# A change to a kernel

A Trainium2 kernel in raw Bass. Each change is traced through the code before it is run; then its result is given, and at the end why.

## The inputs

From the reference program:

~~~python
kernel_name = 'mk_rec_standalone_d1_rec_r8_21c91a'
~~~

The reference program's inputs, by name, type and shape:

~~~text
r_dense: float32 [512, 13]
r_sparse_idx: int32 [512, 26]
L0_rec_emb_tables: float32 [26, 12500, 64]
L0_rec_dw1: float32 [13, 64]
L0_rec_db1: float32 [64]
L0_rec_dw2: float32 [64, 64]
L0_rec_db2: float32 [64]
L0_rec_ow1: float32 [2079, 512]
L0_rec_ob1: float32 [512]
L0_rec_ow2: float32 [512, 256]
L0_rec_ob2: float32 [256]
L0_rec_ow3: float32 [256, 128]
L0_rec_ob3: float32 [128]
L0_rec_ow4: float32 [128, 1]
L0_rec_ob4: float32 [1]
~~~

## The kernel

This version passes the check below.

~~~python
from contextlib import ExitStack
import concourse.bass as bass
from concourse import mybir
B = 512
NF = 26
V = 12500
D = 64
ND = 13
NE = NF + 1
H1, H2, H3 = 512, 256, 128
P = 128
TILES = B // P
FIELD_CHUNKS = NF // 2
QUAD = 32
SLOTS = 7
QUAD_SLOTS = [6, 6, 7, 7]
PLACES = 4 * SLOTS
DENSE_PLACE = SLOTS - 1
IDLE_PLACE = 2 * SLOTS - 1
SPARSE_PLACES = [SLOTS * q + s for q in range(4) for s in range(QUAD_SLOTS[q])]
ONES_ROW = PLACES
CHUNKS = FIELD_CHUNKS + SLOTS
W_GROUP = 2
W_GROUPS = CHUNKS // W_GROUP
EVEN = (FIELD_CHUNKS + 1) // 2
ODD = FIELD_CHUNKS // 2
BANK_FROM = [0, 72, P]
AHEAD = 5
LAYER2_AT = {9: (0, 1), 11: (2,)}
LAG = 2
FIRST, LAST = 0, TILES - 1
PAIR_STEPS = [(0,), (1, 2, 3), (4, 5, 6)]
PARTS = len(PAIR_STEPS)
Z1_STEPS = [(0, 1), (1, 2), (2, 4)]
STEPS = len(Z1_STEPS)
LAYER2_STEPS = [[(0, 0)], [(0, 1), (1, 0), (1, 1)], [(0, 2), (0, 3), (1, 2), (1, 3)]]
DENSE_X, DENSE_W1, DENSE_W2, DENSE_B1, DENSE_B2 = 0, B, B + D, B + 2 * D, B + 2 * D + 1
DENSE_COLS = B + 2 * D + 2
IDENT, OW2, OW3 = 0, P, P + 4 * H2
OW4 = OW3 + 2 * H3
OB2, OB3, OB4 = OW4 + 1, OW4 + 3, OW4 + 4
SMALL_COLS = OW4 + 5
F32 = mybir.dt.float32
I32 = mybir.dt.int32
ACT = mybir.ActivationFunctionType
ALU = mybir.AluOpType
def build(nc, idx, tables, dense_pack, small_pack, w1, out):
    with ExitStack() as ctx:
        def sb(name, shape, dt=F32):
            return ctx.enter_context(nc.sbuf_tensor(name, shape, dt))
        def ps(name, shape):
            return ctx.enter_context(nc.psum_tensor(name, shape, F32))
        def sem(name):
            return ctx.enter_context(nc.semaphore(name))
        idx_raw = sb("idx_raw", [P, TILES, NF], I32)
        idx_wrap = sb("idx_wrap", [P, TILES, NF], I32)
        idx_pos = sb("idx_pos", [P, TILES, NF], I32)
        table_base = sb("table_base", [P, TILES, NF], I32)
        rows = sb("rows", [P, TILES, NF], I32)
        gathered = sb("gathered", [P, NF, D])
        dense_sb = sb("dense_sb", [D, DENSE_COLS])
        small = sb("small", [P, SMALL_COLS])
        dense_h = sb("dense_h", [D, B])
        dense_emb = sb("dense_emb", [D, B])
        w = sb("w", [P, CHUNKS, H1])
        emb = sb("emb", [P, P, PLACES])
        pairs = sb("pairs", [P, SLOTS, P])
        z1 = sb("z1", [P, H1])
        z1t = sb("z1t", [P, H1 // P, P])
        z2t = sb("z2t", [P, H2 // P, P])
        z3t = sb("z3t", [P, P])
        y = sb("y", [1, B])
        ident = small[:, IDENT:IDENT + P]
        ow2 = small[:, OW2:OW2 + 4 * H2].rearrange("p (k n) -> p k n", k=4)
        ow3 = small[:, OW3:OW3 + 2 * H3].rearrange("p (k n) -> p k n", k=2)
        ow4 = small[:, OW4:OW4 + 1]
        turned = [ps(f"turned{i}", [P, 512]) for i in range(2)]
        acc = ps("acc", [P, H1])
        inter = [ps(f"inter{i}", [P, 512]) for i in range(2)]
        bank_a, bank_b, bank_c = (ps(f"bank_{x}", [P, 512]) for x in "abc")
        dense_mm1, dense_mm2 = bank_a[0:D, :], bank_b[0:D, :]
        z1_turned = [bank_a[:, 0:P], bank_b[:, 0:P], bank_c[:, 0:2 * P]]
        z2_ps = [bank_a[:, 0:P], bank_b[:, 0:P]]
        z3_ps = inter[0][:, 0:P]
        y_ps = inter[1][0:1, 0:P]
        idx_in = sem("idx_in")
        later_idx_in = sem("later_idx_in")
        base_made = sem("base_made")
        idx_step = sem("idx_step")
        rows_ready = sem("rows_ready")
        rows_done = sem("rows_done")
        dense_in = sem("dense_in")
        small_in = sem("small_in")
        w_in = [sem(f"w_in{i}") for i in range(W_GROUPS)]
        dense_mm = sem("dense_mm")
        dense_act = sem("dense_act")
        ones_set = sem("ones_set")
        chunk_in = [sem(f"chunk_in{c}") for c in range(FIELD_CHUNKS)]
        chunk_free = sem("chunk_free")
        even_kept = sem("even_kept")
        odd_kept = sem("odd_kept")
        pe_went_on = sem("pe_went_on")
        dense_placed = sem("dense_placed")
        inter_done = sem("inter_done")
        moved_act = sem("moved_act")
        moved_dve = sem("moved_dve")
        acc_done = sem("acc_done")
        z1_done = sem("z1_done")
        z1_turn = sem("z1_turn")
        z1t_done = sem("z1t_done")
        z2_mm = sem("z2_mm")
        z2_act = sem("z2_act")
        z2_dve = sem("z2_dve")
        z3_mm = sem("z3_mm")
        z3_act = sem("z3_act")
        y_mm = sem("y_mm")
        y_done = sem("y_done")
        y_out = sem("y_out")
        block = ctx.enter_context(nc.Block())
        def place(s):
            return SPARSE_PLACES[s]
        def move(copy, k, quads):
            b0, b1 = BANK_FROM[k:k + 2]
            for j in quads:
                for q in range(4):
                    top = QUAD_SLOTS[q]
                    src = inter[k][QUAD * j:QUAD * j + PLACES, 0:(b1 - b0) // 4 * PLACES] \
                        .rearrange("p (n g) -> p n g", g=PLACES)[:, :, SLOTS * q:SLOTS * q + top]
                    dst = pairs[QUAD * q:QUAD * q + PLACES, 0:top, b0:b1] \
                        .rearrange("p s (n j) -> p n s j", j=4)[:, :, :, j]
                    last = copy(dst, src)
            return last
        @block.sync
        def _(sp):
            sp.dma_start(idx_raw[:, 0:1, :], idx[:, 0:1, :]).then_inc(idx_in, 16)
            sp.dma_start(idx_raw[:, 1:TILES, :], idx[:, 1:TILES, :]).then_inc(later_idx_in, 16)
            for g in range(W_GROUPS):
                groups = slice(g * W_GROUP, (g + 1) * W_GROUP)
                sp.dma_start(w[:, groups, :], w1[:, groups, :]).then_inc(w_in[g], 16)
            sp.wait_ge(y_done, TILES)
            sp.dma_start(out, y[:]).then_inc(y_out, 16)
            sp.wait_ge(y_out, 16)
        @block.gpsimd
        def _(pool):
            nc.gpsimd.iota(table_base[:], pattern=[[0, TILES], [V, NF]], base=0,
                           channel_multiplier=0).then_inc(base_made, 1)
            for t in range(TILES):
                pool.wait_ge(rows_ready if t == 0 else rows_done, 1)
                if t:
                    pool.wait_ge(chunk_free, (t + 1) * FIELD_CHUNKS)
                    pool.wait_ge(inter_done, 2 * t)
                for s in range(NF):
                    pool.indirect_dma_start(
                        out=gathered[:, s, :], out_offset=None, in_=tables,
                        in_offset=bass.IndirectOffsetOnAxis(ap=rows[:, t, s:s + 1], axis=0),
                    ).then_inc(chunk_in[s // 2], 16)
        @block.tensor
        def _(pe):
            pe.sem_inc(chunk_free, FIELD_CHUNKS)
            pe.wait_ge(dense_in, 16)
            nc.tensor.matmul(dense_mm1, dense_sb[0:ND, DENSE_W1:DENSE_W1 + D],
                             dense_sb[0:ND, DENSE_X:DENSE_X + B], start=True, stop=True).then_inc(dense_mm, 1)
            pe.wait_ge(dense_act, 1)
            nc.tensor.matmul(dense_mm2, dense_sb[:, DENSE_W2:DENSE_W2 + D],
                             dense_h[:], start=True, stop=True).then_inc(dense_mm, 1)
            pe.wait_ge(small_in, 16)
            def kept(t, c, more):
                if c % 2 == 0:
                    pe.wait_ge(even_kept, t * EVEN + c // 2 + more)
                else:
                    pe.wait_ge(odd_kept, t * ODD + c // 2 + more)
            def turn(t, c, first=False):
                pe.wait_ge(chunk_in[c], t * 32 + 32)
                if c >= 2 or not first:
                    kept(t, c, 0)
                nc.tensor.transpose(turned[c % 2][:, 0:P], gathered[:, 2 * c:2 * c + 2, :]
                                    .rearrange("p f d -> p (f d)"), ident).then_inc(chunk_free, 1)
            def field_product(t, c, first=False):
                kept(t, c, 1)
                if first and c % W_GROUP == 0:
                    pe.wait_ge(w_in[c // W_GROUP], 16)
                nc.tensor.matmul(acc[:], emb[:, :, place(2 * c)], w[:, c, :], start=(c == 0), stop=False)
            def interactions(t):
                kept(t, FIELD_CHUNKS - 1, 1)
                kept(t, FIELD_CHUNKS - 2, 1)
                pe.wait_ge(dense_placed, t + 1)
                pe.sem_inc(pe_went_on, 1)
                for k in range(2):
                    for b in range(BANK_FROM[k], BANK_FROM[k + 1]):
                        j, n = b % 4, (b - BANK_FROM[k]) // 4
                        mm = nc.tensor.matmul(inter[k][QUAD * j:QUAD * j + PLACES, n * PLACES:(n + 1) * PLACES],
                                              emb[0:D, b, :], emb[0:D, b, :], start=True, stop=True)
                    mm.then_inc(inter_done, 1)
            def pair_product(t, part, first=False):
                if part == 0:
                    pe.wait_ge(moved_act, t * 2 + 2)
                    pe.wait_ge(moved_dve, t * 2 + 2)
                    if first:
                        for g in range((FIELD_CHUNKS + 1) // W_GROUP, W_GROUPS):
                            pe.wait_ge(w_in[g], 16)
                for slot in PAIR_STEPS[part]:
                    last = slot == SLOTS - 1
                    mm = nc.tensor.matmul(acc[:], pairs[:, slot, :], w[:, FIELD_CHUNKS + slot, :],
                                          start=False, stop=last)
                if last:
                    mm.then_inc(acc_done, 1)
            def z1_to_features(t):
                for step, (k0, k1) in enumerate(Z1_STEPS):
                    pe.wait_ge(z1_done, t * STEPS + step + 1)
                    for k in range(k0, k1):
                        mm = nc.tensor.transpose(z1_turned[step][:, (k - k0) * P:(k - k0 + 1) * P],
                                                 z1[:, k * P:(k + 1) * P], ident)
                    mm.then_inc(z1_turn, 1)
            def layer2(t, steps=range(STEPS)):
                for step in steps:
                    pe.wait_ge(z1t_done, t * STEPS + step + 1)
                    for m, k in LAYER2_STEPS[step]:
                        mm = nc.tensor.matmul(z2_ps[m], ow2[:, k, m * P:(m + 1) * P],
                                              z1t[:, k, :], start=(k == 0), stop=(k == H1 // P - 1))
                        if k == H1 // P - 1:
                            mm.then_inc(z2_mm, 1)
            def layer3(t):
                pe.wait_ge(z2_act, t + 1)
                nc.tensor.matmul(z3_ps, ow3[:, 0, :], z2t[:, 0, :], start=True, stop=False)
                pe.wait_ge(z2_dve, t + 1)
                nc.tensor.matmul(z3_ps, ow3[:, 1, :], z2t[:, 1, :], start=False, stop=True) \
                  .then_inc(z3_mm, 1)
            def layer4(t):
                pe.wait_ge(z3_act, t + 1)
                nc.tensor.matmul(y_ps, ow4, z3t[:], start=True, stop=True).then_inc(y_mm, 1)
            for c in range(AHEAD):
                turn(0, c, first=True)
            for c in range(AHEAD):
                field_product(0, c, first=True)
            def tile(t, first=False, last=False):
                for c in range(AHEAD, FIELD_CHUNKS):
                    turn(t, c)
                    if c - LAG >= AHEAD:
                        field_product(t, c - LAG, first)
                    if last and c in LAYER2_AT:
                        layer2(t - 1, LAYER2_AT[c])
                held = FIELD_CHUNKS - (2 if last else 1)
                for c in range(FIELD_CHUNKS - LAG, held):
                    field_product(t, c, first)
                interactions(t)
                for c in range(held, FIELD_CHUNKS):
                    field_product(t, c, first)
                if not first and not last:
                    layer2(t - 1)
                for part in range(PARTS):
                    if not last:
                        turn(t + 1, part)
                    pair_product(t, part, first)
                if not last:
                    turn(t + 1, PARTS)
                if not first:
                    layer3(t - 1)
                z1_to_features(t)
                if not last:
                    field_product(t + 1, 0)
                    for c in range(PARTS + 1, AHEAD):
                        turn(t + 1, c)
                    field_product(t + 1, 1)
                if not first:
                    layer4(t - 1)
                if not last:
                    for c in range(2, AHEAD):
                        field_product(t + 1, c)
            tile(FIRST, first=True)
            with pe.Fori(FIRST + 1, LAST) as t:
                tile(t)
            tile(LAST, last=True)
            layer2(LAST)
            layer3(LAST)
            layer4(LAST)
        @block.scalar
        def _(act):
            act.dma_start(dense_sb[:], dense_pack).then_inc(dense_in, 16)
            act.dma_start(small[:], small_pack).then_inc(small_in, 16)
            act.wait_ge(dense_in, 16)
            act.wait_ge(dense_mm, 1)
            nc.scalar.activation(dense_h[:], dense_mm1, ACT.Relu,
                                 bias=dense_sb[:, DENSE_B1:DENSE_B1 + 1]).then_inc(dense_act, 1)
            act.wait_ge(dense_mm, 2)
            nc.scalar.activation(dense_emb[:], dense_mm2, ACT.Relu,
                                 bias=dense_sb[:, DENSE_B2:DENSE_B2 + 1]).then_inc(dense_act, 1)
            def keep(t, c):
                bank = turned[c % 2]
                act.wait_ge(chunk_free, t * FIELD_CHUNKS + FIELD_CHUNKS + c + 1)
                nc.scalar.activation(emb[:, :, place(2 * c)], bank[:, 0:P], ACT.Copy)
                nc.scalar.activation(emb[0:D, :, place(2 * c + 1)], bank[D:P, 0:P], ACT.Copy) \
                  .then_inc(even_kept, 1)
            def dense_place(t):
                tile = bass.ds(t * P, P)
                nc.scalar.activation(emb[0:D, :, DENSE_PLACE], dense_emb[:, tile], ACT.Copy)
                nc.scalar.activation(pairs[0:D, SLOTS - 1, :], dense_emb[:, tile], ACT.Copy).then_inc(dense_placed, 1)
            def moves(t):
                for k in range(2):
                    act.wait_ge(inter_done, t * 2 + k + 1)
                    move(lambda dst, src: nc.scalar.activation(dst, src, ACT.Copy), k, (0, 1)) \
                        .then_inc(moved_act, 1)
            def z1_relu(t):
                act.wait_ge(acc_done, t + 1)
                for k0, k1 in Z1_STEPS:
                    nc.scalar.activation(z1[:, k0 * P:k1 * P], acc[:, k0 * P:k1 * P], ACT.Relu).then_inc(z1_done, 1)
            def z2_relu(t):
                act.wait_ge(z2_mm, t * 2 + 1)
                nc.scalar.activation(z2t[:, 0, :], z2_ps[0], ACT.Relu,
                                     bias=small[:, OB2:OB2 + 1]).then_inc(z2_act, 1)
            def z3_relu(t):
                act.wait_ge(z3_mm, t + 1)
                nc.scalar.activation(z3t[:], z3_ps, ACT.Relu,
                                     bias=small[:, OB3:OB3 + 1]).then_inc(z3_act, 1)
            def tile(t, first=False, last=False):
                for c in range(AHEAD + AHEAD % 2, FIELD_CHUNKS, 2):
                    keep(t, c)
                if last:
                    z2_relu(t - 1)
                moves(t)
                if not first and not last:
                    z2_relu(t - 1)
                if not last:
                    for c in range(0, PARTS, 2):
                        keep(t + 1, c)
                z1_relu(t)
                if not first:
                    z3_relu(t - 1)
                if not last:
                    for c in range(PARTS + PARTS % 2, AHEAD, 2):
                        keep(t + 1, c)
                    dense_place(t + 1)
            act.wait_ge(ones_set, 2)
            act.wait_ge(dense_act, 2)
            dense_place(FIRST)
            for c in range(0, AHEAD, 2):
                keep(0, c)
            tile(FIRST, first=True)
            with act.Fori(FIRST + 1, LAST) as t:
                tile(t)
            tile(LAST, last=True)
            z2_relu(LAST)
            z3_relu(LAST)
        @block.vector
        def _(dve):
            dve.wait_ge(idx_in, 16)
            def row_numbers(n, tiles, to, done):
                nc.vector.tensor_scalar(idx_wrap[:, tiles, :], idx_raw[:, tiles, :], 0, V, ALU.is_lt, ALU.mult) \
                  .then_inc(idx_step, 1)
                dve.wait_ge(idx_step, n + 1)
                nc.vector.scalar_tensor_tensor(idx_pos[:, tiles, :], idx_raw[:, tiles, :], -V,
                                               idx_wrap[:, tiles, :], ALU.max, ALU.add).then_inc(idx_step, 1)
                dve.wait_ge(idx_step, n + 2)
                dve.wait_ge(base_made, 1)
                nc.vector.scalar_tensor_tensor(to, idx_pos[:, tiles, :], V - 1, table_base[:, tiles, :],
                                               ALU.min, ALU.add).then_inc(done, 1)
            row_numbers(0, slice(0, 1), rows[:, 0:1, :], rows_ready)
            dve.wait_ge(later_idx_in, 16)
            row_numbers(2, slice(1, TILES), rows[:, 1:TILES, :], rows_done)
            nc.vector.memset(pairs[:], 1.0).then_inc(ones_set, 1)
            nc.vector.memset(emb[:, :, IDLE_PLACE], 0.0).then_inc(ones_set, 1)
            dve.wait_ge(small_in, 16)
            def keep(t, c):
                bank = turned[c % 2]
                dve.wait_ge(chunk_free, t * FIELD_CHUNKS + FIELD_CHUNKS + c + 1)
                nc.vector.tensor_copy(emb[:, :, place(2 * c)], bank[:, 0:P])
                nc.vector.tensor_copy(emb[0:D, :, place(2 * c + 1)], bank[D:P, 0:P]).then_inc(odd_kept, 1)
            def moves(t):
                for k in range(2):
                    dve.wait_ge(inter_done, t * 2 + k + 1)
                    move(nc.vector.tensor_copy, k, (2, 3)).then_inc(moved_dve, 1)
            def z1_features(t):
                for step, (k0, k1) in enumerate(Z1_STEPS):
                    dve.wait_ge(z1_turn, t * STEPS + step + 1)
                    nc.vector.tensor_copy(z1t[:, k0:k1, :], z1_turned[step].rearrange("p (k b) -> p k b", b=P)) \
                      .then_inc(z1t_done, 1)
            def z2_relu(t):
                dve.wait_ge(z2_mm, t * 2 + 2)
                nc.vector.tensor_scalar(z2t[:, 1, :], z2_ps[1], small[:, OB2 + 1:OB2 + 2], 0.0,
                                        ALU.add, ALU.max).then_inc(z2_dve, 1)
            def outputs(t):
                dve.wait_ge(y_mm, t + 1)
                nc.vector.tensor_scalar(y[:, bass.ds(t * P, P)], y_ps, small[0:1, OB4:OB4 + 1], None,
                                        ALU.add).then_inc(y_done, 1)
            def tile(t, first=False, last=False):
                for c in range(AHEAD + 1 - AHEAD % 2, FIELD_CHUNKS, 2):
                    keep(t, c)
                if last:
                    z2_relu(t - 1)
                moves(t)
                if not first and not last:
                    z2_relu(t - 1)
                if not last:
                    for c in range(1, PARTS, 2):
                        keep(t + 1, c)
                z1_features(t)
                if not last:
                    for c in range(PARTS + 1 - PARTS % 2, AHEAD, 2):
                        keep(t + 1, c)
                if not first:
                    outputs(t - 1)
            for c in range(1, AHEAD, 2):
                keep(0, c)
            tile(FIRST, first=True)
            with dve.Fori(FIRST + 1, LAST) as t:
                tile(t)
            tile(LAST, last=True)
            z2_relu(LAST)
            outputs(LAST)
def lay_out(inputs):
    import numpy as np
    def given(name):
        return np.asarray(inputs[name])
    ow1 = given("L0_rec_ow1")
    w1 = np.zeros((P, CHUNKS, H1), ow1.dtype)
    fields = ow1[D:NE * D].reshape(FIELD_CHUNKS, P, H1)
    w1[:, 0:FIELD_CHUNKS] = fields.transpose(1, 0, 2)
    places = [DENSE_PLACE, *SPARSE_PLACES]
    for g in range(1, NE):
        q, slot = divmod(places[g], SLOTS)
        for f in range(g):
            pair = NE * D + f * NE - f * (f + 1) // 2 + g - f - 1
            w1[QUAD * q + places[f], FIELD_CHUNKS + slot] = ow1[pair]
    w1[0:D, CHUNKS - 1] = ow1[0:D]
    w1[ONES_ROW, FIELD_CHUNKS] = given("L0_rec_ob1")
    dense_pack = np.zeros((D, DENSE_COLS), ow1.dtype)
    dense_pack[0:ND, DENSE_X:DENSE_X + B] = given("r_dense").T
    dense_pack[0:ND, DENSE_W1:DENSE_W1 + D] = given("L0_rec_dw1")
    dense_pack[:, DENSE_W2:DENSE_W2 + D] = given("L0_rec_dw2")
    dense_pack[:, DENSE_B1] = given("L0_rec_db1")
    dense_pack[:, DENSE_B2] = given("L0_rec_db2")
    small = np.zeros((P, SMALL_COLS), ow1.dtype)
    small[:, IDENT:IDENT + P] = np.eye(P, dtype=ow1.dtype)
    small[:, OW2:OW2 + 4 * H2] = given("L0_rec_ow2").reshape(4, P, H2).transpose(1, 0, 2).reshape(P, -1)
    small[:, OW3:OW3 + 2 * H3] = given("L0_rec_ow3").reshape(2, P, H3).transpose(1, 0, 2).reshape(P, -1)
    small[:, OW4:OW4 + 1] = given("L0_rec_ow4")
    small[:, OB2:OB2 + 2] = given("L0_rec_ob2").reshape(2, P).T
    small[:, OB3] = given("L0_rec_ob3")
    small[0, OB4] = given("L0_rec_ob4")[0]
    idx = given("r_sparse_idx").reshape(TILES, P, NF).transpose(1, 0, 2)
    return {
        "idx": np.ascontiguousarray(idx),
        "tables": given("L0_rec_emb_tables").reshape(NF * V, D),
        "dense_pack": dense_pack,
        "small_pack": small,
        "w1": w1,
    }
def kernel(**inputs):
    import concourse.bacc as bacc
    from concourse.bass_utils import run_bass_kernel_spmd
    nc = bacc.Bacc("TRN2", target_bir_lowering=False, num_devices=1)
    arrays = lay_out(inputs)
    args = [nc.dram_tensor(name, a.shape, mybir.dt.from_np(a.dtype), kind="ExternalInput").ap()
            for name, a in arrays.items()]
    out = nc.dram_tensor("out", (1, B), F32, kind="ExternalOutput").ap()
    build(nc, *args, out)
    got = run_bass_kernel_spmd(nc, [arrays], core_ids=[0])
    return got.results[0]["out"].reshape(B, 1)
~~~

## The check

Each version is built for the chip and then run in the instruction-level simulator with its race detector on. The run must end, and the outputs must be finite and agree with the reference within bounds. A version can fail by a data race, a semaphore race, a deadlock, NaN or inf, wrong values, a read of memory that it has not written, or a refusal by the build. The simulator fills memory that was never written with NaN and refuses most reads of bytes that still belong to an earlier tile. The race detector takes semaphore waits and drains, with what follows from them, as order. Queue order serves between TensorE's matmuls and transposes, except in the row-tile case below; on another engine it does not order a compute instruction's write after an earlier compute instruction's read, whatever the distance. It also counts as data races, when nothing orders them, two engines on one PSUM bank and 32-partition quadrant, reads included; two matmuls from different row tiles of one tiling mode into one bank and quadrant; and two Pool instructions in which different Q7 cores both read or both write the same 16 partitions, the cores being counted from each operand's start partition. A wait on an engine's compute instruction covers its earlier compute instructions. Most reads of SBUF or PSUM bytes last written under another tensor's name are refused, padding included.

## Change 1, to the kernel above

~~~diff
--- before.py
+++ after.py
@@ -10,29 +10,27 @@
 H1, H2, H3 = 512, 256, 128
 P = 128
 TILES = B // P
+LAST = TILES - 1
 FIELD_CHUNKS = NF // 2
 QUAD = 32
+GROUPS = [(0, 4), (4, 8), (8, 12), (12, 13)]
+NG = len(GROUPS)
 SLOTS = 7
 QUAD_SLOTS = [6, 6, 7, 7]
 PLACES = 4 * SLOTS
 DENSE_PLACE = SLOTS - 1
 IDLE_PLACE = 2 * SLOTS - 1
-SPARSE_PLACES = [SLOTS * q + s for q in range(4) for s in range(QUAD_SLOTS[q])]
+EVEN_PLACE = 2 * SLOTS
+ODD_PLACES = [0, 1, 2, 3, 7, 8, 9, 10, 4, 5, 11, 12, 27]
 ONES_ROW = PLACES
 CHUNKS = FIELD_CHUNKS + SLOTS
-W_GROUP = 2
+W_GROUP = 4
 W_GROUPS = CHUNKS // W_GROUP
-EVEN = (FIELD_CHUNKS + 1) // 2
-ODD = FIELD_CHUNKS // 2
 BANK_FROM = [0, 72, P]
-AHEAD = 5
-LAYER2_AT = {9: (0, 1), 11: (2,)}
-LAG = 2
-FIRST, LAST = 0, TILES - 1
-PAIR_STEPS = [(0,), (1, 2, 3), (4, 5, 6)]
-PARTS = len(PAIR_STEPS)
+EARLY = LAST * P
 Z1_STEPS = [(0, 1), (1, 2), (2, 4)]
 STEPS = len(Z1_STEPS)
+K1 = H1 // P
 LAYER2_STEPS = [[(0, 0)], [(0, 1), (1, 0), (1, 1)], [(0, 2), (0, 3), (1, 2), (1, 3)]]
 DENSE_X, DENSE_W1, DENSE_W2, DENSE_B1, DENSE_B2 = 0, B, B + D, B + 2 * D, B + 2 * D + 1
 DENSE_COLS = B + 2 * D + 2
@@ -44,6 +42,8 @@
 I32 = mybir.dt.int32
 ACT = mybir.ActivationFunctionType
 ALU = mybir.AluOpType
+def place(field):
+    return EVEN_PLACE + field // 2 if field % 2 == 0 else ODD_PLACES[field // 2]
 def build(nc, idx, tables, dense_pack, small_pack, w1, out):
     with ExitStack() as ctx:
         def sb(name, shape, dt=F32):
@@ -66,9 +66,9 @@
         emb = sb("emb", [P, P, PLACES])
         pairs = sb("pairs", [P, SLOTS, P])
         z1 = sb("z1", [P, H1])
-        z1t = sb("z1t", [P, H1 // P, P])
-        z2t = sb("z2t", [P, H2 // P, P])
-        z3t = sb("z3t", [P, P])
+        z1t = sb("z1t", [P, K1, B])
+        z2t = sb("z2t", [P, H2 // P, B])
+        z3t = sb("z3t", [P, B])
         y = sb("y", [1, B])
         ident = small[:, IDENT:IDENT + P]
         ow2 = small[:, OW2:OW2 + 4 * H2].rearrange("p (k n) -> p k n", k=4)
@@ -79,10 +79,6 @@
         inter = [ps(f"inter{i}", [P, 512]) for i in range(2)]
         bank_a, bank_b, bank_c = (ps(f"bank_{x}", [P, 512]) for x in "abc")
         dense_mm1, dense_mm2 = bank_a[0:D, :], bank_b[0:D, :]
-        z1_turned = [bank_a[:, 0:P], bank_b[:, 0:P], bank_c[:, 0:2 * P]]
-        z2_ps = [bank_a[:, 0:P], bank_b[:, 0:P]]
-        z3_ps = inter[0][:, 0:P]
-        y_ps = inter[1][0:1, 0:P]
         idx_in = sem("idx_in")
         later_idx_in = sem("later_idx_in")
         base_made = sem("base_made")
@@ -95,11 +91,10 @@
         dense_mm = sem("dense_mm")
         dense_act = sem("dense_act")
         ones_set = sem("ones_set")
-        chunk_in = [sem(f"chunk_in{c}") for c in range(FIELD_CHUNKS)]
-        chunk_free = sem("chunk_free")
-        even_kept = sem("even_kept")
-        odd_kept = sem("odd_kept")
-        pe_went_on = sem("pe_went_on")
+        group_in = [sem(f"group_in{g}") for g in range(NG)]
+        group_turned = sem("group_turned")
+        kept_act = sem("kept_act")
+        kept_dve = sem("kept_dve")
         dense_placed = sem("dense_placed")
         inter_done = sem("inter_done")
         moved_act = sem("moved_act")
@@ -117,8 +112,24 @@
         y_done = sem("y_done")
         y_out = sem("y_out")
         block = ctx.enter_context(nc.Block())
-        def place(s):
-            return SPARSE_PLACES[s]
+        def evens(g):
+            c0, c1 = GROUPS[g]
+            return emb[:, :, EVEN_PLACE + c0:EVEN_PLACE + c1].rearrange("p b c -> p c b")
+        def odds(g):
+            c0, c1 = GROUPS[g]
+            if g == 2:
+                return emb[0:D, :, 0:2 * SLOTS].rearrange("p b (h s) -> p h s b", s=SLOTS)[:, :, 4:6, :]
+            first = ODD_PLACES[c0]
+            return emb[0:D, :, first:first + c1 - c0].rearrange("p b c -> p c b")
+        def turned_odds(g):
+            c0, c1 = GROUPS[g]
+            bank = turned[g % 2][D:P, 0:(c1 - c0) * P]
+            if g == 2:
+                return bank.rearrange("p (h s b) -> p h s b", h=2, s=2)
+            return bank.rearrange("p (c b) -> p c b", b=P)
+        def turned_all(g):
+            c0, c1 = GROUPS[g]
+            return turned[g % 2][:, 0:(c1 - c0) * P].rearrange("p (c b) -> p c b", b=P)
         def move(copy, k, quads):
             b0, b1 = BANK_FROM[k:k + 2]
             for j in quads:
@@ -137,26 +148,27 @@
             for g in range(W_GROUPS):
                 groups = slice(g * W_GROUP, (g + 1) * W_GROUP)
                 sp.dma_start(w[:, groups, :], w1[:, groups, :]).then_inc(w_in[g], 16)
-            sp.wait_ge(y_done, TILES)
+            sp.wait_ge(y_done, 2)
             sp.dma_start(out, y[:]).then_inc(y_out, 16)
             sp.wait_ge(y_out, 16)
         @block.gpsimd
         def _(pool):
             nc.gpsimd.iota(table_base[:], pattern=[[0, TILES], [V, NF]], base=0,
                            channel_multiplier=0).then_inc(base_made, 1)
+            pool.wait_ge(rows_ready, 1)
             for t in range(TILES):
-                pool.wait_ge(rows_ready if t == 0 else rows_done, 1)
+                if t == 1:
+                    pool.wait_ge(rows_done, 1)
                 if t:
-                    pool.wait_ge(chunk_free, (t + 1) * FIELD_CHUNKS)
                     pool.wait_ge(inter_done, 2 * t)
-                for s in range(NF):
-                    pool.indirect_dma_start(
-                        out=gathered[:, s, :], out_offset=None, in_=tables,
-                        in_offset=bass.IndirectOffsetOnAxis(ap=rows[:, t, s:s + 1], axis=0),
-                    ).then_inc(chunk_in[s // 2], 16)
+                for g, (c0, c1) in enumerate(GROUPS):
+                    for s in range(2 * c0, 2 * c1):
+                        pool.indirect_dma_start(
+                            out=gathered[:, s, :], out_offset=None, in_=tables,
+                            in_offset=bass.IndirectOffsetOnAxis(ap=rows[:, t, s:s + 1], axis=0),
+                        ).then_inc(group_in[g], 16)
         @block.tensor
         def _(pe):
-            pe.sem_inc(chunk_free, FIELD_CHUNKS)
             pe.wait_ge(dense_in, 16)
             nc.tensor.matmul(dense_mm1, dense_sb[0:ND, DENSE_W1:DENSE_W1 + D],
                              dense_sb[0:ND, DENSE_X:DENSE_X + B], start=True, stop=True).then_inc(dense_mm, 1)
@@ -164,115 +176,90 @@
             nc.tensor.matmul(dense_mm2, dense_sb[:, DENSE_W2:DENSE_W2 + D],
                              dense_h[:], start=True, stop=True).then_inc(dense_mm, 1)
             pe.wait_ge(small_in, 16)
-            def kept(t, c, more):
-                if c % 2 == 0:
-                    pe.wait_ge(even_kept, t * EVEN + c // 2 + more)
-                else:
-                    pe.wait_ge(odd_kept, t * ODD + c // 2 + more)
-            def turn(t, c, first=False):
-                pe.wait_ge(chunk_in[c], t * 32 + 32)
-                if c >= 2 or not first:
-                    kept(t, c, 0)
-                nc.tensor.transpose(turned[c % 2][:, 0:P], gathered[:, 2 * c:2 * c + 2, :]
-                                    .rearrange("p f d -> p (f d)"), ident).then_inc(chunk_free, 1)
-            def field_product(t, c, first=False):
-                kept(t, c, 1)
-                if first and c % W_GROUP == 0:
-                    pe.wait_ge(w_in[c // W_GROUP], 16)
-                nc.tensor.matmul(acc[:], emb[:, :, place(2 * c)], w[:, c, :], start=(c == 0), stop=False)
+            def turn(t, g):
+                c0, c1 = GROUPS[g]
+                pe.wait_ge(group_in[g], (t + 1) * 2 * (c1 - c0) * 16)
+                for c in range(c0, c1):
+                    mm = nc.tensor.transpose(turned[g % 2][:, (c - c0) * P:(c - c0 + 1) * P],
+                                             gathered[:, 2 * c:2 * c + 2, :].rearrange("p f d -> p (f d)"), ident)
+                mm.then_inc(group_turned, 1)
+            def kept(t, g):
+                pe.wait_ge(kept_dve if g % 2 else kept_act, t * 2 + g // 2 + 1)
+            def field_products(t, g):
+                kept(t, g)
+                if t == 0:
+                    pe.wait_ge(w_in[g], 16)
+                for c in range(*GROUPS[g]):
+                    nc.tensor.matmul(acc[:], emb[:, :, place(2 * c)], w[:, c, :], start=(c == 0), stop=False)
             def interactions(t):
-                kept(t, FIELD_CHUNKS - 1, 1)
-                kept(t, FIELD_CHUNKS - 2, 1)
                 pe.wait_ge(dense_placed, t + 1)
-                pe.sem_inc(pe_went_on, 1)
+                kept(t, 3)
                 for k in range(2):
                     for b in range(BANK_FROM[k], BANK_FROM[k + 1]):
                         j, n = b % 4, (b - BANK_FROM[k]) // 4
                         mm = nc.tensor.matmul(inter[k][QUAD * j:QUAD * j + PLACES, n * PLACES:(n + 1) * PLACES],
                                               emb[0:D, b, :], emb[0:D, b, :], start=True, stop=True)
                     mm.then_inc(inter_done, 1)
-            def pair_product(t, part, first=False):
-                if part == 0:
-                    pe.wait_ge(moved_act, t * 2 + 2)
-                    pe.wait_ge(moved_dve, t * 2 + 2)
-                    if first:
-                        for g in range((FIELD_CHUNKS + 1) // W_GROUP, W_GROUPS):
-                            pe.wait_ge(w_in[g], 16)
-                for slot in PAIR_STEPS[part]:
-                    last = slot == SLOTS - 1
-                    mm = nc.tensor.matmul(acc[:], pairs[:, slot, :], w[:, FIELD_CHUNKS + slot, :],
-                                          start=False, stop=last)
-                if last:
-                    mm.then_inc(acc_done, 1)
-            def z1_to_features(t):
-                for step, (k0, k1) in enumerate(Z1_STEPS):
-                    pe.wait_ge(z1_done, t * STEPS + step + 1)
+            def pair_product(t):
+                if t == 0:
+                    pe.wait_ge(w_in[W_GROUPS - 1], 16)
+                pe.wait_ge(moved_act, t + 1)
+                pe.wait_ge(moved_dve, t + 1)
+                for s in range(SLOTS):
+                    mm = nc.tensor.matmul(acc[:], pairs[:, s, :], w[:, FIELD_CHUNKS + s, :],
+                                          start=False, stop=(s == SLOTS - 1))
+                mm.then_inc(acc_done, 1)
+            def z1_to_features(t, steps, banks):
+                for step, (k0, k1) in enumerate(steps):
+                    pe.wait_ge(z1_done, t + step + 1)
                     for k in range(k0, k1):
-                        mm = nc.tensor.transpose(z1_turned[step][:, (k - k0) * P:(k - k0 + 1) * P],
+                        mm = nc.tensor.transpose(banks[step][:, (k - k0) * P:(k - k0 + 1) * P],
                                                  z1[:, k * P:(k + 1) * P], ident)
                     mm.then_inc(z1_turn, 1)
-            def layer2(t, steps=range(STEPS)):
-                for step in steps:
-                    pe.wait_ge(z1t_done, t * STEPS + step + 1)
-                    for m, k in LAYER2_STEPS[step]:
-                        mm = nc.tensor.matmul(z2_ps[m], ow2[:, k, m * P:(m + 1) * P],
-                                              z1t[:, k, :], start=(k == 0), stop=(k == H1 // P - 1))
-                        if k == H1 // P - 1:
+            def layer2(samples, done, steps, banks):
+                n = samples.stop - samples.start
+                for step, products in enumerate(steps):
+                    pe.wait_ge(z1t_done, done + step + 1)
+                    for m, k in products:
+                        mm = nc.tensor.matmul(banks[m][:, 0:n], ow2[:, k, m * P:(m + 1) * P],
+                                              z1t[:, k, samples], start=(k == 0), stop=(k == K1 - 1))
+                        if k == K1 - 1:
                             mm.then_inc(z2_mm, 1)
-            def layer3(t):
-                pe.wait_ge(z2_act, t + 1)
-                nc.tensor.matmul(z3_ps, ow3[:, 0, :], z2t[:, 0, :], start=True, stop=False)
-                pe.wait_ge(z2_dve, t + 1)
-                nc.tensor.matmul(z3_ps, ow3[:, 1, :], z2t[:, 1, :], start=False, stop=True) \
+            def layer3(samples, half, bank):
+                n = samples.stop - samples.start
+                pe.wait_ge(z2_act, half + 1)
+                nc.tensor.matmul(bank[:, 0:n], ow3[:, 0, :], z2t[:, 0, samples], start=True, stop=False)
+                pe.wait_ge(z2_dve, half + 1)
+                nc.tensor.matmul(bank[:, 0:n], ow3[:, 1, :], z2t[:, 1, samples], start=False, stop=True) \
                   .then_inc(z3_mm, 1)
-            def layer4(t):
-                pe.wait_ge(z3_act, t + 1)
-                nc.tensor.matmul(y_ps, ow4, z3t[:], start=True, stop=True).then_inc(y_mm, 1)
-            for c in range(AHEAD):
-                turn(0, c, first=True)
-            for c in range(AHEAD):
-                field_product(0, c, first=True)
-            def tile(t, first=False, last=False):
-                for c in range(AHEAD, FIELD_CHUNKS):
-                    turn(t, c)
-                    if c - LAG >= AHEAD:
-                        field_product(t, c - LAG, first)
-                    if last and c in LAYER2_AT:
-                        layer2(t - 1, LAYER2_AT[c])
-                held = FIELD_CHUNKS - (2 if last else 1)
-                for c in range(FIELD_CHUNKS - LAG, held):
-                    field_product(t, c, first)
+            def layer4(samples, half, bank):
+                n = samples.stop - samples.start
+                pe.wait_ge(z3_act, half + 1)
+                nc.tensor.matmul(bank[0:1, 0:n], ow4, z3t[:, samples], start=True, stop=True).then_inc(y_mm, 1)
+            early, late = slice(0, EARLY), slice(EARLY, B)
+            for t in range(TILES):
+                turn(t, 0)
+                if t == LAST:
+                    layer2(early, LAST - 1, [[(m, k) for m in range(2) for k in range(K1)]], (bank_a, bank_b))
+                field_products(t, 0)
+                turn(t, 1)
+                if t == LAST:
+                    layer3(early, 0, bank_c)
+                field_products(t, 1)
+                turn(t, 2)
+                if t == LAST:
+                    layer4(early, 0, bank_a)
+                field_products(t, 2)
+                turn(t, 3)
                 interactions(t)
-                for c in range(held, FIELD_CHUNKS):
-                    field_product(t, c, first)
-                if not first and not last:
-                    layer2(t - 1)
-                for part in range(PARTS):
-                    if not last:
-                        turn(t + 1, part)
-                    pair_product(t, part, first)
-                if not last:
-                    turn(t + 1, PARTS)
-                if not first:
-                    layer3(t - 1)
-                z1_to_features(t)
-                if not last:
-                    field_product(t + 1, 0)
-                    for c in range(PARTS + 1, AHEAD):
-                        turn(t + 1, c)
-                    field_product(t + 1, 1)
-                if not first:
-                    layer4(t - 1)
-                if not last:
-                    for c in range(2, AHEAD):
-                        field_product(t + 1, c)
-            tile(FIRST, first=True)
-            with pe.Fori(FIRST + 1, LAST) as t:
-                tile(t)
-            tile(LAST, last=True)
-            layer2(LAST)
-            layer3(LAST)
-            layer4(LAST)
+                field_products(t, 3)
+                pair_product(t)
+                if t < LAST:
+                    z1_to_features(t, [(0, K1)], [bank_c])
+            z1_to_features(LAST, Z1_STEPS, (bank_a, bank_b, bank_c))
+            layer2(late, LAST, LAYER2_STEPS, (bank_a, bank_b))
+            layer3(late, 1, turned[0])
+            layer4(late, 1, turned[1])
         @block.scalar
         def _(act):
             act.dma_start(dense_sb[:], dense_pack).then_inc(dense_in, 16)
@@ -284,66 +271,53 @@
             act.wait_ge(dense_mm, 2)
             nc.scalar.activation(dense_emb[:], dense_mm2, ACT.Relu,
                                  bias=dense_sb[:, DENSE_B2:DENSE_B2 + 1]).then_inc(dense_act, 1)
-            def keep(t, c):
-                bank = turned[c % 2]
-                act.wait_ge(chunk_free, t * FIELD_CHUNKS + FIELD_CHUNKS + c + 1)
-                nc.scalar.activation(emb[:, :, place(2 * c)], bank[:, 0:P], ACT.Copy)
-                nc.scalar.activation(emb[0:D, :, place(2 * c + 1)], bank[D:P, 0:P], ACT.Copy) \
-                  .then_inc(even_kept, 1)
+            act.wait_ge(small_in, 16)
+            def keep(t, g):
+                act.wait_ge(group_turned, t * NG + g + 1)
+                nc.scalar.activation(evens(g), turned_all(g), ACT.Copy)
+                nc.scalar.activation(odds(g), turned_odds(g), ACT.Copy).then_inc(kept_act, 1)
             def dense_place(t):
-                tile = bass.ds(t * P, P)
+                tile = slice(t * P, (t + 1) * P)
                 nc.scalar.activation(emb[0:D, :, DENSE_PLACE], dense_emb[:, tile], ACT.Copy)
                 nc.scalar.activation(pairs[0:D, SLOTS - 1, :], dense_emb[:, tile], ACT.Copy).then_inc(dense_placed, 1)
             def moves(t):
                 for k in range(2):
                     act.wait_ge(inter_done, t * 2 + k + 1)
-                    move(lambda dst, src: nc.scalar.activation(dst, src, ACT.Copy), k, (0, 1)) \
-                        .then_inc(moved_act, 1)
-            def z1_relu(t):
+                    last = move(lambda dst, src: nc.scalar.activation(dst, src, ACT.Copy), k, (0, 1))
+                last.then_inc(moved_act, 1)
+            def z1_relu(t, steps):
                 act.wait_ge(acc_done, t + 1)
-                for k0, k1 in Z1_STEPS:
+                for k0, k1 in steps:
                     nc.scalar.activation(z1[:, k0 * P:k1 * P], acc[:, k0 * P:k1 * P], ACT.Relu).then_inc(z1_done, 1)
-            def z2_relu(t):
-                act.wait_ge(z2_mm, t * 2 + 1)
-                nc.scalar.activation(z2t[:, 0, :], z2_ps[0], ACT.Relu,
+            def z2_relu(samples, half, bank):
+                act.wait_ge(z2_mm, half * 2 + 1)
+                nc.scalar.activation(z2t[:, 0, samples], bank[:, 0:samples.stop - samples.start], ACT.Relu,
                                      bias=small[:, OB2:OB2 + 1]).then_inc(z2_act, 1)
-            def z3_relu(t):
-                act.wait_ge(z3_mm, t + 1)
-                nc.scalar.activation(z3t[:], z3_ps, ACT.Relu,
+            def z3_relu(samples, half, bank):
+                act.wait_ge(z3_mm, half + 1)
+                nc.scalar.activation(z3t[:, samples], bank[:, 0:samples.stop - samples.start], ACT.Relu,
                                      bias=small[:, OB3:OB3 + 1]).then_inc(z3_act, 1)
-            def tile(t, first=False, last=False):
-                for c in range(AHEAD + AHEAD % 2, FIELD_CHUNKS, 2):
-                    keep(t, c)
-                if last:
-                    z2_relu(t - 1)
-                moves(t)
-                if not first and not last:
-                    z2_relu(t - 1)
-                if not last:
-                    for c in range(0, PARTS, 2):
-                        keep(t + 1, c)
-                z1_relu(t)
-                if not first:
-                    z3_relu(t - 1)
-                if not last:
-                    for c in range(PARTS + PARTS % 2, AHEAD, 2):
-                        keep(t + 1, c)
-                    dense_place(t + 1)
+            early, late = slice(0, EARLY), slice(EARLY, B)
             act.wait_ge(ones_set, 2)
             act.wait_ge(dense_act, 2)
-            dense_place(FIRST)
-            for c in range(0, AHEAD, 2):
-                keep(0, c)
-            tile(FIRST, first=True)
-            with act.Fori(FIRST + 1, LAST) as t:
-                tile(t)
-            tile(LAST, last=True)
-            z2_relu(LAST)
-            z3_relu(LAST)
+            dense_place(0)
+            for t in range(TILES):
+                keep(t, 0)
+                if t == LAST:
+                    z2_relu(early, 0, bank_a)
+                keep(t, 2)
+                if t == LAST:
+                    z3_relu(early, 0, bank_c)
+                moves(t)
+                z1_relu(t, Z1_STEPS if t == LAST else [(0, K1)])
+                if t < LAST:
+                    dense_place(t + 1)
+            z2_relu(late, 1, bank_a)
+            z3_relu(late, 1, turned[0])
         @block.vector
         def _(dve):
             dve.wait_ge(idx_in, 16)
-            def row_numbers(n, tiles, to, done):
+            def row_numbers(n, tiles, done):
                 nc.vector.tensor_scalar(idx_wrap[:, tiles, :], idx_raw[:, tiles, :], 0, V, ALU.is_lt, ALU.mult) \
                   .then_inc(idx_step, 1)
                 dve.wait_ge(idx_step, n + 1)
@@ -351,61 +325,51 @@
                                                idx_wrap[:, tiles, :], ALU.max, ALU.add).then_inc(idx_step, 1)
                 dve.wait_ge(idx_step, n + 2)
                 dve.wait_ge(base_made, 1)
-                nc.vector.scalar_tensor_tensor(to, idx_pos[:, tiles, :], V - 1, table_base[:, tiles, :],
-                                               ALU.min, ALU.add).then_inc(done, 1)
-            row_numbers(0, slice(0, 1), rows[:, 0:1, :], rows_ready)
+                nc.vector.scalar_tensor_tensor(rows[:, tiles, :], idx_pos[:, tiles, :], V - 1,
+                                               table_base[:, tiles, :], ALU.min, ALU.add).then_inc(done, 1)
+            row_numbers(0, slice(0, 1), rows_ready)
             dve.wait_ge(later_idx_in, 16)
-            row_numbers(2, slice(1, TILES), rows[:, 1:TILES, :], rows_done)
+            row_numbers(2, slice(1, TILES), rows_done)
             nc.vector.memset(pairs[:], 1.0).then_inc(ones_set, 1)
             nc.vector.memset(emb[:, :, IDLE_PLACE], 0.0).then_inc(ones_set, 1)
             dve.wait_ge(small_in, 16)
-            def keep(t, c):
-                bank = turned[c % 2]
-                dve.wait_ge(chunk_free, t * FIELD_CHUNKS + FIELD_CHUNKS + c + 1)
-                nc.vector.tensor_copy(emb[:, :, place(2 * c)], bank[:, 0:P])
-                nc.vector.tensor_copy(emb[0:D, :, place(2 * c + 1)], bank[D:P, 0:P]).then_inc(odd_kept, 1)
+            def keep(t, g):
+                dve.wait_ge(group_turned, t * NG + g + 1)
+                nc.vector.tensor_copy(evens(g), turned_all(g))
+                nc.vector.tensor_copy(odds(g), turned_odds(g)).then_inc(kept_dve, 1)
             def moves(t):
                 for k in range(2):
                     dve.wait_ge(inter_done, t * 2 + k + 1)
-                    move(nc.vector.tensor_copy, k, (2, 3)).then_inc(moved_dve, 1)
-            def z1_features(t):
-                for step, (k0, k1) in enumerate(Z1_STEPS):
-                    dve.wait_ge(z1_turn, t * STEPS + step + 1)
-                    nc.vector.tensor_copy(z1t[:, k0:k1, :], z1_turned[step].rearrange("p (k b) -> p k b", b=P)) \
+                    last = move(nc.vector.tensor_copy, k, (2, 3))
+                last.then_inc(moved_dve, 1)
+            def z1_features(t, steps, banks):
+                for step, (k0, k1) in enumerate(steps):
+                    dve.wait_ge(z1_turn, t + step + 1)
+                    nc.vector.tensor_copy(z1t[:, k0:k1, t * P:(t + 1) * P],
+                                          banks[step][:, 0:(k1 - k0) * P].rearrange("p (k b) -> p k b", b=P)) \
                       .then_inc(z1t_done, 1)
-            def z2_relu(t):
-                dve.wait_ge(z2_mm, t * 2 + 2)
-                nc.vector.tensor_scalar(z2t[:, 1, :], z2_ps[1], small[:, OB2 + 1:OB2 + 2], 0.0,
-                                        ALU.add, ALU.max).then_inc(z2_dve, 1)
-            def outputs(t):
-                dve.wait_ge(y_mm, t + 1)
-                nc.vector.tensor_scalar(y[:, bass.ds(t * P, P)], y_ps, small[0:1, OB4:OB4 + 1], None,
-                                        ALU.add).then_inc(y_done, 1)
-            def tile(t, first=False, last=False):
-                for c in range(AHEAD + 1 - AHEAD % 2, FIELD_CHUNKS, 2):
-                    keep(t, c)
-                if last:
-                    z2_relu(t - 1)
+            def z2_relu(samples, half, bank):
+                dve.wait_ge(z2_mm, half * 2 + 2)
+                nc.vector.tensor_scalar(z2t[:, 1, samples], bank[:, 0:samples.stop - samples.start],
+                                        small[:, OB2 + 1:OB2 + 2], 0.0, ALU.add, ALU.max).then_inc(z2_dve, 1)
+            def outputs(samples, half, bank):
+                dve.wait_ge(y_mm, half + 1)
+                nc.vector.tensor_scalar(y[:, samples], bank[0:1, 0:samples.stop - samples.start],
+                                        small[0:1, OB4:OB4 + 1], None, ALU.add).then_inc(y_done, 1)
+            early, late = slice(0, EARLY), slice(EARLY, B)
+            for t in range(TILES):
+                if t == LAST:
+                    z2_relu(early, 0, bank_b)
+                keep(t, 1)
+                keep(t, 3)
                 moves(t)
-                if not first and not last:
-                    z2_relu(t - 1)
-                if not last:
-                    for c in range(1, PARTS, 2):
-                        keep(t + 1, c)
-                z1_features(t)
-                if not last:
-                    for c in range(PARTS + 1 - PARTS % 2, AHEAD, 2):
-                        keep(t + 1, c)
-                if not first:
-                    outputs(t - 1)
-            for c in range(1, AHEAD, 2):
-                keep(0, c)
-            tile(FIRST, first=True)
-            with dve.Fori(FIRST + 1, LAST) as t:
-                tile(t)
-            tile(LAST, last=True)
-            z2_relu(LAST)
-            outputs(LAST)
+                if t == LAST:
+                    outputs(early, 0, bank_a)
+                if t < LAST:
+                    z1_features(t, [(0, K1)], [bank_c])
+            z1_features(LAST, Z1_STEPS, (bank_a, bank_b, bank_c))
+            z2_relu(late, 1, bank_b)
+            outputs(late, 1, turned[1])
 def lay_out(inputs):
     import numpy as np
     def given(name):
@@ -414,7 +378,7 @@
     w1 = np.zeros((P, CHUNKS, H1), ow1.dtype)
     fields = ow1[D:NE * D].reshape(FIELD_CHUNKS, P, H1)
     w1[:, 0:FIELD_CHUNKS] = fields.transpose(1, 0, 2)
-    places = [DENSE_PLACE, *SPARSE_PLACES]
+    places = [DENSE_PLACE, *(place(s) for s in range(NF))]
     for g in range(1, NE):
         q, slot = divmod(places[g], SLOTS)
         for f in range(g):
~~~

### Trace

1. Hunks in order.
- Constants: `LAST`, `GROUPS`, `EVEN_PLACE`, `ODD_PLACES`, `W_GROUP = 4`, `EARLY` = 384, `K1` = 4. Field-to-place map moves to a global `place`.
- `z1t`, `z2t`, `z3t` widen to B columns. Fixed PSUM aliases `z1_turned`, `z2_ps`, `z3_ps`, `y_ps` go.
- Semaphores: `chunk_in`, `chunk_free`, `even_kept`, `odd_kept`, `pe_went_on` go; `group_in`, `group_turned`, `kept_act`, `kept_dve` come. View helpers `evens`, `odds`, `turned_odds`, `turned_all` appear.
- SP waits `y_done` 2. Pool gathers by group, gated by `inter_done`.
- PE: tiles unrolled; four chunks per `turned` bank; layers 2 to 4 run once for 384 samples (inside the last tile) and once for 128, in banks a, b, c and `turned`.
- ACT and DVE follow suit. `lay_out` uses the new `place`.

2. Places. Even fields take 14..26; odd fields take 0..3, 7..10, 4, 5, 11, 12, 27. Together with dense 6 and idle 13, all 28 are used once. `QUAD_SLOTS` [6,6,7,7] covers 0..5, 7..12, 14..20, 21..27, so 6 and 13 are never moved. For g = 2, `[:, :, 4:6, :]` over `(h s)` with s = 7 gives 4, 5, 11, 12, matching chunks 8..11 and the `(h s b)` order of the bank. Groups 0, 1 and 3 give 0..3, 7..10 and 27. Source and destination shapes agree: [64,4,128], [64,2,2,128], [64,1,128]. `lay_out` builds its weights from the same map.

3. Space and operands. SBUF grows by 6144 + 3072 + 1536 bytes per partition, to about 98 KiB; this is far below the limit. Four 128-column transposes fill exactly one 2 KiB bank, and the 384-column layer outputs fit one bank. No Pool operand is in PSUM.

4. Weights. `W_GROUPS` = 5. Chunks 0-3, 4-7, 8-11, 12-15, 16-19 arrive on `w_in[0..4]`. `field_products(0, g)` waits `w_in[g]`, which covers its chunks. Pair products use chunks 13..19: group 3 was awaited at g = 3 and group 4 is awaited in `pair_product`.

5. Can a `group_in` wait be met by the wrong DMAs? Group 0 has 8 DMAs of 16, so it waits 128, 256, 384, 512; group 3 waits 32 to 128. Tile 1 gathers only after `inter_done` 2, and `interactions(0)` follows all of tile 0's waits and transposes on PE. So 128 means all eight landed, and `gathered` is no longer read when overwritten. Tile 1 also waits `rows_done`.

6. `turned` banks. `turn(t,2)` rewrites `turned[0]` after `field_products(t,0)` waited `kept_act` 2t+1; `turn(t,3)` rewrites `turned[1]` after `kept_dve` 2t+1. `turn(t+1,0)` comes after `kept_act` 2t+2, and `turn(t+1,1)` after `kept_dve` 2t+2. With t = 0, 1, 3 these values are 1/2, 3/4, 7/8, which equal what the two keeps per tile post.

7. `emb` and `pairs`. `keep(t+1,0)` waits `group_turned` 4(t+1)+1, incremented by a PE transpose after every tile t read. `dense_place(t+1)` follows `z1_relu(t)`, which waits `acc_done`, so `pair_product(t)` is done. `moves(t)` waits `inter_done`, posted after `pair_product(t-1)`. First fills: the memsets reach PE through `ones_set` and `dense_placed`. Partitions 64..127 of odd places are unwritten, but only `emb[0:D, b, :]` and even places are read.

8. `acc`, `inter` and `z1`. `field_products(t+1,0)` restarts `acc` after `z1_to_features(t)` waited `z1_done` t+1, which is the single full-width relu. `interactions(t+1)` rewrites `inter` after `moved_act` and `moved_dve` t+1. `z1_relu(t+1)` waits `acc_done` t+2, after PE's earlier reads of `z1`.

9. Counts at the end. `z1_done`, `z1_turn` and `z1t_done` stand at 3 after tiles 0..2; the last tile uses 4, 5, 6. `layer2(early, 2, one step)` waits 3. `z2_mm` goes 1, 2 then 3, 4; the waits are half*2+1 and +2. `y_done` reaches 2. Deadlock at LAST? PE runs turn 0, layer2, fp 0, turn 1, layer3 (needs ACT `z2_relu` after `keep(3,0)`, and DVE `z2_relu` first), fp 1, turn 2, layer4 (needs `z3_relu` after `keep(3,2)`, whose count 15 turn 2 posts). Every wait has an earlier supplier, so there is no cycle.

10. Bank c. `z1_to_features(t+1)` rewrites what DVE's `z1_features(t)` reads. That read precedes `keep(t+1,1)` on DVE, and PE waits `kept_dve` for it. `layer3(early)` comes after `z1t_done` 3. The final transpose into `bank_c` comes after `layer4` waited `z3_act` 1. All of these are ordered.

11. Bank b. `dense_mm2` was read by ACT before `dense_placed`. `layer2(early)` output is read by DVE `z2_relu`, and `layer3` waits `z2_dve` 1 before the last `z1_to_features`. It holds.

12. Bank a. `layer4(early, 0, bank_a)` overwrites the z2 half after `z2_act` 1, which is ordered. DVE then reads it: `outputs(early, 0, bank_a)` waits `y_mm` 1, but stands after `moves(t)` in DVE's last trip. PE next writes the bank in `z1_to_features(LAST, Z1_STEPS, (bank_a, bank_b, bank_c))`, step 0. What makes that write follow DVE's read?
- Its only wait is `pe.wait_ge(z1_done, t + step + 1)`, value 4, from ACT's relu.
- That relu waits `acc_done` 4, from `pair_product(3)`, which waits `moved_dve` 4.
- `moved_dve` 4 is posted by the last instruction of `moves(3)`, the one before `outputs(early)`. A wait covers earlier instructions, not the next one.
- `outputs` posts `y_done`, and only SP waits on it: `sp.wait_ge(y_done, 2)`.

So no chain orders the read of `bank_a[0:1, 0:384]` before the transpose into `bank_a[:, 0:128]`. Both touch quadrant 0 of that bank and share bytes in partition 0. The Trainium skill's PSUM page says TensorE writing while VectorE reads one bank and quadrant raises a collision and must be semaphore-guarded. Seven pair matmuls and a relu probably lie between them in time, but that is distance, not order.

13. Remaining places. `layer2(late)` writes `bank_a` after `z1t_done` 4 and `bank_b` after 5, so those are ordered. `turned[0]` and `turned[1]` in the late layers were released by `kept_act` 8 and `kept_dve` 8. The output DMA waits for both halves of `y`.

14. Weighing. Placement, counts, first writes, legality and progress all hold. The one fault is the unordered pair on `bank_a`: DVE's early output read against PE's last z1 transpose. It rests on absent semaphore order, so a detector that goes by waits should report it on the normal schedule. Values would likely be right otherwise. The forecast is a data race.

Verdict before the run: it fails with a data race (chance of passing: 5 in 100).

### Result

The version failed with a data race.

~~~text
PsumBankConflict: PSUM bank conflict (core 0): PE WRITE(bank_a) and the earlier DVE READ(bank_a) both use PSUM bank 5, partitions 0-31, and nothing orders them: the earlier instruction is DVE instruction #93 and engine PE is only synchronized with DVE instructions through #92.
Prior Instruction I-1398 : DVE TensorScalarPtr wait:S[y_mm]>=1 out=[dt.float32@y_set:[[512, 1], [1, 384]]] in=[dt.float32@bank_a_set:[[512, 1], [1, 384]], dt.float32@small_set+1412:[[1413, 1], [1, 1]]] op0=AluOpType.add reverse0=False op1=AluOpType.bypass reverse1=False apply_transpose=False is_tensor_scalar_addr=False is_scalar_tensor_tensor=False is_tensor_tensor_scan=False negate_second_output=False  update:S[y_done]++1
Current Instruction I-1117 :  PE Matmult wait:S[z1_done]>=4 out=[dt.float32@bank_a_set:[[512, 128], [1, 128]]] in=[dt.float32@small_set:[[1413, 128], [1, 128]], dt.float32@z1_set:[[512, 128], [1, 128]]] start_tensor_calc=True stop_tensor_calc=True is_transpose=True tile_size=(128, 128) tile_position=(0, 0)  update:S[z1_turn]++1
~~~

## Trying a fix

Step 12 found it. PE instruction I-1117, waiting `z1_done` 4, writes `bank_a`; I-1398 is `outputs(early, 0, bank_a)`, DVE instruction #93, which posts `y_done`. PE is synchronized through #92 only. The repair makes PE wait for `y_done` 1 before the last `z1_to_features`.

~~~diff
--- before.py
+++ after.py
@@ -257,4 +257,5 @@
                 if t < LAST:
                     z1_to_features(t, [(0, K1)], [bank_c])
+            pe.wait_ge(y_done, 1)
             z1_to_features(LAST, Z1_STEPS, (bank_a, bank_b, bank_c))
             layer2(late, LAST, LAYER2_STEPS, (bank_a, bank_b))
~~~

The first `y_done` increment comes only from the early output read, so the wait orders that read before every later PE write to `bank_a`. Its suppliers, `y_mm` 1 and `moves(3)`, need nothing PE issues after the wait, so no deadlock arises. The second increment follows `y_mm` 2, posted after the wait, so the count is safe. A hidden fault elsewhere is the remaining risk, but the uses of banks b, c and `turned` recount as ordered. Chance of passing: 93 in 100.

The patched version passed the check.

The run confirms that `pe.wait_ge(y_done, 1)` closes the race and that the simulator shows no other fault; the patched version was not run on a chip. It cures the fault, as a real wait now covers the read. It gives up the overlap of the last z1 transposes with the early output read. Issuing `outputs(early, 0, bank_a)` before `moves(t)` is another place, since `moved_dve` 4 would then cover it.

## Why change 1 failed

The Trainium skill's PSUM page gives one half of the deciding rule: accesses of two engines to one bank and quadrant must be guarded by semaphores. The check gives the other half: a wait on an engine's compute instruction covers that instruction and the engine's earlier compute instructions, and not a later one.

Before the change the outputs lay in `inter[1]`. DVE's next `keep` or, at the end, `z2_relu(LAST)` came after `outputs`, and PE waited for its `odd_kept` or `z2_dve` before rewriting that bank. Whether a chip would be hit by the failing order is not settled.

The trace in hindsight. The forecast before the first run was right. Step 12 decided it: it named both accesses, the chain ending at `moved_dve` 4, and the missing wait on `y_done`.

Step 3 is false in one figure: "to about 98 KiB". The printed SBUF tensors sum to 98,364 bytes per partition, about 96 KiB. The conclusion that space suffices holds.

The patched version shows that the other bank, `acc`, `inter`, `emb` and gather orders of steps 5 to 11 and 13 satisfy the check. No second fault was named.

To carry over. When memory is reused across engines, a PSUM bank and quadrant or the same bytes of SBUF, follow for each reader the wait, or the chain of waits, that leads to the next writer. Where the reader is a compute instruction, check that it is the compute instruction on its own engine that posts the first semaphore of that chain, or comes before it. A read placed after that instruction is not covered by that chain and needs another.
